# A change to a kernel

A Trainium2 kernel in raw Bass for eight cores. Each change is traced through the code before it is run; then its result is given, and at the end why.

## The inputs

From the reference program:

~~~python
kernel_name = 'mk_seq_preln_d1_jaxref_2048_6dfbfe'
def setup_inputs(seed: int = 0):
    np.random.seed(seed)
    _w = jnp.asarray
    def _L0_attn_setup():
        import jax, jax.numpy as jnp
        import numpy as np
        IN_FEATURES = 2048
        HEAD_NUM = 64
        D = IN_FEATURES // HEAD_NUM
        SCALE = float(np.sqrt(D))
        key = jax.random.key(seed)
        ks = jax.random.split(key, 9)
        F = IN_FEATURES
        x = jax.random.normal(ks[0], (4, 1024, F), dtype=jnp.float32)
        w = lambda k: jax.random.normal(k, (F, F), dtype=jnp.float32) * 0.02
        b = lambda k: jax.random.normal(k, (F,), dtype=jnp.float32) * 0.01
        return {'x': x, 'Wq': w(ks[1]), 'bq': b(ks[2]), 'Wk': w(ks[3]), 'bk': b(ks[4]), 'Wv': w(ks[5]), 'bv': b(ks[6]), 'Wo': w(ks[7]), 'bo': b(ks[8])}
    _L0_attn_in = _L0_attn_setup()
    def _L0_ffn_setup():
        import jax, jax.numpy as jnp
        import numpy as np
        DIM = 2048
        HID = 5632
        ZERO_POINT = 128.0
        def _qlinear(x, wq, scale):
            W = (wq.astype(jnp.float32) - ZERO_POINT) * scale[:, None]
            return jnp.einsum('bsd,hd->bsh', x, W)
        key = jax.random.key(seed)
        ks = jax.random.split(key, 7)
        B, S = (4, 2048)
        sg = jax.random.uniform(ks[1], (HID,)) * (0.02 / np.sqrt(DIM)) + 0.0001
        su = jax.random.uniform(ks[3], (HID,)) * (0.02 / np.sqrt(DIM)) + 0.0001
        sd = jax.random.uniform(ks[5], (DIM,)) * (0.02 / np.sqrt(HID)) + 0.0001
        return {'x': jax.random.normal(ks[0], (B, S, DIM), dtype=jnp.float32), 'wq_gate': jax.random.randint(ks[2], (HID, DIM), 0, 256, dtype=jnp.int32), 's_gate': sg, 'wq_up': jax.random.randint(ks[4], (HID, DIM), 0, 256, dtype=jnp.int32), 's_up': su, 'wq_down': jax.random.randint(ks[6], (DIM, HID), 0, 256, dtype=jnp.int32), 's_down': sd}
    _L0_ffn_in = _L0_ffn_setup()
    _d = {
        "L0_attn_x": _L0_attn_in["x"],
        "L0_attn_Wq": _L0_attn_in["Wq"],
        "L0_attn_bq": _L0_attn_in["bq"],
        "L0_attn_Wk": _L0_attn_in["Wk"],
        "L0_attn_bk": _L0_attn_in["bk"],
        "L0_attn_Wv": _L0_attn_in["Wv"],
        "L0_attn_bv": _L0_attn_in["bv"],
        "L0_attn_Wo": _L0_attn_in["Wo"],
        "L0_attn_bo": _L0_attn_in["bo"],
        "L0_ffn_wq_gate": _L0_ffn_in["wq_gate"],
        "L0_ffn_s_gate": _L0_ffn_in["s_gate"],
        "L0_ffn_wq_up": _L0_ffn_in["wq_up"],
        "L0_ffn_s_up": _L0_ffn_in["s_up"],
        "L0_ffn_wq_down": _L0_ffn_in["wq_down"],
        "L0_ffn_s_down": _L0_ffn_in["s_down"],
    }
    _x0 = _d["L0_attn_x"]
    _d["L0_attn_x"] = jax.random.normal(jax.random.fold_in(jax.random.key(seed), 1), (2, 4096, 2048), dtype=_x0.dtype)
    del _x0
    return _d
~~~

## The kernel

This version passes the check below. Parts that the changes do not touch are left out, as marked.

~~~python
import math
import numpy as np
import concourse.bass as bass
import concourse.mybir as mybir
from concourse.bass_utils import run_bass_kernel_spmd
F32 = mybir.dt.float32
BF16 = mybir.dt.bfloat16
I32 = mybir.dt.int32
AF = mybir.ActivationFunctionType
ALU = mybir.AluOpType
AX = mybir.AxisListType
D = 2048
HID = 5632
NH = 32
NP = 16
TB = 4096
TO = 1024
INVS = 1.0 / math.sqrt(32.0)
EPS = 1e-5
# ... lines 20 to 96 stand in the diff
    xb = nc.dram_tensor("xb", [TB, D], F32, kind="ExternalInput")
    wq = nc.dram_tensor("wq", [16, 128, D], F32, kind="ExternalInput")
    wk = nc.dram_tensor("wk", [16, 128, D], F32, kind="ExternalInput")
    wv = nc.dram_tensor("wv", [16, 128, D], F32, kind="ExternalInput")
    wo = nc.dram_tensor("wo", [4, 128, 16 * 512], F32, kind="ExternalInput")
# ... lines 102 to 113 left out
    featd = nc.dram_tensor("featd", [NP, 128, TO], BF16)
    wob = nc.dram_tensor("wob", [4, 128, 16 * 512], BF16)
    PB = 16512
    off = [PB]
    def alloc(name, shape, dtype, at=None):
        a = off[0] if at is None else at
        t = nc.alloc_sbuf_tensor_at(name, shape, dtype, offset=a)
        if at is None:
            per = mybir.dt.size(dtype)
            for s in shape[1:]:
                per *= s
            off[0] = a + ((per + 31) // 32) * 32
        return t
# ... lines 127 to 132 left out
    bks = alloc("bks", [128, 16], F32)
    bvs = alloc("bvs", [128, 16], F32)
# ... lines 135 to 141 left out
    stat = [alloc("stat0", [128, 24], F32), alloc("stat1", [128, 24], F32)]
    mv = [alloc("mv0", [128, 2], F32), alloc("mv1", [128, 2], F32)]
    rstd = [alloc("rstd0", [128, 1], F32), alloc("rstd1", [128, 1], F32)]
    negmr = [alloc("negmr0", [128, 1], F32), alloc("negmr1", [128, 1], F32)]
    nmean = [alloc("nmean0", [128, 1], F32), alloc("nmean1", [128, 1], F32)]
    lnv = [alloc("lnv0", [128, 1], F32), alloc("lnv1", [128, 1], F32)]
    sgc = alloc("sgc", [128, NHC], F32)
    suc = alloc("suc", [128, NHC], F32)
    epst = alloc("epst", [128, 1], F32)
    n128 = alloc("n128", [128, 1], F32)
    neg1 = alloc("neg1", [128, 1], F32)
    P_END = off[0]
    R1 = ((P_END + 63) // 64) * 64
    R2 = R1 + 32768
    R3 = R2 + 32768
    FL = R3 + 65536
    lnxT = alloc("lnxT", [128, 16 * TB], BF16, at=R1)
    off[0] = FL
    kk, vv, qq, pt, wb = [None] * 2, [None] * 2, [None] * 2, [None] * 2, [None] * 2
    VC = 64 + 32 * 192
    kk[0] = alloc("kk0", [128, TB], BF16)
    vv[0] = alloc("vv0", [128, VC], BF16)
    wb[0] = alloc("wb0", [128, D], BF16)
    wb[1] = alloc("wb1", [128, D], BF16)
    vts = [alloc("vts0", [128, 512], BF16), alloc("vts1", [128, 512], BF16)]
    sq = [alloc("sq0", [128, 512], BF16), alloc("sq1", [128, 512], BF16)]
    qq[0] = [alloc("qq00", [128, TO], BF16), alloc("qq01", [128, TO], BF16)]
    LA = off[0]
    kk[1] = alloc("kk1", [128, TB], BF16)
# ... lines 171 to 173 left out
    qq[1] = [alloc("qq10", [128, TO], BF16), alloc("qq11", [128, TO], BF16)]
    LB = off[0]
    avs = alloc("avs", [128, TO], F32)
# ... lines 177 to 188 stand in the diff
    owbf = [alloc("owbf0", [128, 16 * 512], BF16, at=R1),
            alloc("owbf1", [128, 16 * 512], BF16, at=R1 + 16384),
            alloc("owbf2", [128, 16 * 512], BF16, at=G1),
            alloc("owbf3", [128, 16 * 512], BF16, at=G1 + 16384)]
    ln2xT = alloc("ln2xT", [128, 16 * TO], BF16, at=R2)
    ln2st = [alloc("ln2st0", [128, D], BF16, at=LA + 24576),
             alloc("ln2st1", [128, D], BF16, at=LA + 28672)]
    bob = alloc("bob", [128, D], F32, at=LB)
    gub = alloc("gub", [128, GRP * TO], BF16, at=R1)
    wdbA = alloc("wdbA", [128, 4 * D], BF16, at=R1 + 16384)
    wdbB = alloc("wdbB", [128, 4 * D], BF16, at=G1)
    sdb = alloc("sdb", [128, D], F32, at=G1 + 16384)
    wdi = alloc("wdi", [128, D], I32, at=G1 + 24576)
    gsil = alloc("gsil", [128, TO], BF16, at=G1 + 32768)
    wgi = [alloc("wgi0", [128, D], I32, at=LA),
           alloc("wgi1", [128, D], I32, at=LA + 24576)]
    wui = [alloc("wui0", [128, D], I32, at=LA + 8192),
           alloc("wui1", [128, D], I32, at=LB)]
    wgb = alloc("wgb", [128, D], BF16, at=LA + 16384)
    wub = alloc("wub", [128, D], BF16, at=LA + 20480)
    assert G1 + 34816 <= LA and LA + 32768 <= LB and LB + 8192 <= 229344
    PSA = nc.alloc_psum_tensor("PSA", [128, 4096], F32)
    def bkf(b, n=1):
        return PSA[:, b * 512:(b + n) * 512]
    def bkb(b, n=1):
# ... lines 214 to 239 stand in the diff
        sem(n) for n in ("p_qk", "a_ex", "p_av", "v_av", "v_rc", "v_fn", "d_f", "d_ft"))
    d_wc, d_bo, v_bo, p_o, v_o = (sem(n) for n in ("d_wc", "d_bo", "v_bo", "p_o", "v_o"))
    d_res = [sem("d_res%d" % i) for i in range(8)]
    d_wo = [sem("d_wo%d" % i) for i in range(4)]
    w_st, w_ag, w_nm, b_lnv, b_rs, b_sh, b_ln, p_l2, v_l2, b_l2 = (
        sem(n) for n in ("w_st", "w_ag", "w_nm", "b_lnv", "b_rs", "b_sh", "b_ln", "p_l2", "v_l2", "b_l2"))
    d_sd, d_dn = sem("d_sd"), sem("d_dn")
    d_g = [sem("d_g0"), sem("d_g1")]
    d_u = [sem("d_u0"), sem("d_u1")]
    a_gw, a_uw, v_dw, p_g, p_u, a_si, v_gu, p_d, v_d, d_out = (
        sem(n) for n in ("a_gw", "a_uw", "v_dw", "p_g", "p_u", "a_si", "v_gu", "p_d", "v_d", "d_out"))
# ... lines 251 to 269 stand in the diff
            if w >= 1:
                for g in VORD[w][4:]:
                    turn_values(w, g)
                e.wait_ge(v_fn, 8 * w)
                e.dma_start(out=featd[w - 1], in_=fst[:, :]).then_inc(d_f, 16)
            if w + 1 < NP:
                for g in VORD[w + 1][:4]:
                    turn_values(w + 1, g)
        e.wait_ge(p_mm, NG)
        e.wait_ge(v_ev, EV0[NG])
        e.wait_ge(p_av, 32 * (NP - 1))
        for s in range(2):
            e.wait_ge(d_v[s], 16 * 4 * NP)
        e.wait_ge(d_f, 16 * (NP - 1))
        e.dma_start(out=fts3[:, 0:NP - 1, :],
                    in_=featd.ap().rearrange("a p t -> p a t")[:, 0:NP - 1, :]).then_inc(d_ft, 16)
        e.wait_ge(d_wc, 64)
        for f in range(4):
            e.dma_start(out=owbf[f][:, :], in_=wob[f]).then_inc(d_wo[f], 16)
        for i in range(8):
            e.dma_start(out=res[:, i * D:(i + 1) * D],
                        in_=xb[i * 128:(i + 1) * 128, :]).then_inc(d_res[i], 16)
        e.wait_ge(p_av, NB)
        e.wait_ge(a_ex, 2 * NB)
# ... lines 294 to 312 left out
            e.dma_start(out=out[i * 128:(i + 1) * 128, :],
                        in_=res[:, i * D:(i + 1) * D]).then_inc(d_out, 16)
        e.wait_ge(d_out, 128)
# ... lines 316 to 336 stand in the diff
                        (ldst[:, :], 0.0), (lds2[:, :], 0.0)):
            e.memset(t_, val).then_inc(g_set, 1)
        e.wait_ge(g_set, 8)
        for dst, src in ((ldst[0:16, 0:128], bq), (ldst[32:48, 0:128], bk), (ldst[64:80, 0:128], bv),
                         (lds2[0:44, 0:128], sg), (lds2[64:108, 0:128], su)):
            e.dma_start(out=dst, in_=src.ap().rearrange("(a c) -> a c", c=128)).then_inc(d_rows, 16)
        e.affine_select(out=identb[:, :], in_=identb[:, :], compare_op=ALU.not_equal, fill=1.0,
                        base=0, pattern=[[-1, 128]], channel_multiplier=1).then_inc(g_ident, 1)
        e.affine_select(out=identf[:, :], in_=identf[:, :], compare_op=ALU.not_equal, fill=1.0,
# ... lines 346 to 351 stand in the diff
                        base=0, pattern=[[-1, 64]], channel_multiplier=1).then_inc(g_ident, 1)
        e.wait_ge(g_ident, 4)
        for r in (0, 64):
            e.memset(onesd[r:r + 64, r:r + 64], 1.0).then_inc(g_set, 1)
            e.memset(onesd[r:r + 64, 64 - r:128 - r], 0.0).then_inc(g_set, 1)
            e.wait_ge(g_set, 10 + r // 32)
        e.memset(vv[0][:, :], 1.0).then_inc(g_one, 1)
# ... lines 359 to 368 stand in the diff
            if p + 1 < NP:
                load_weight(p + 1, "q")
            for x in range(10, 12):
# ... lines 372 to 380 stand in the diff
                    in_=bo.ap().unsqueeze(0).partition_broadcast(128)).then_inc(d_bo, 16)
        e.wait_ge(p_o, 32)
        e.dma_start(out=sdb[:, :],
                    in_=sd.ap().unsqueeze(0).partition_broadcast(128)).then_inc(d_sd, 16)
    def vector(e):
        def half(p, h, g):
            r, c = (g // 4) * 64, h * 2048 + (g % 4) * 512
            return kk[p % 2][r:r + 64, c:c + 512]
        def empty(p, w, i):
            n = GIX[(p, w, i)]
            ps = bkf(BANK[n])
            e.wait_ge(p_mm, n + 1)
            if w == "q":
                for h in range(2):
                    for r in (0, 64):
                        e.tensor_scalar(out=qq[p % 2][h][r:r + 64, i * 512:(i + 1) * 512],
                                        in0=ps[h * 64:(h + 1) * 64, :],
                                        scalar1=bqs[h * 64:(h + 1) * 64, p:p + 1], scalar2=INVS,
                                        op0=ALU.add, op1=ALU.mult).then_inc(v_ev, 1)
            elif w == "k":
                for h in range(2):
                    e.tensor_scalar(out=half(p, h, i), in0=ps[h * 64:(h + 1) * 64, :],
                                    scalar1=bks[h * 64:(h + 1) * 64, p:p + 1], scalar2=None,
                                    op0=ALU.add).then_inc(v_ev, 1)
            elif w == "v":
                s, k = VORD[p].index(i) % 2, 4 * p + VORD[p].index(i) // 2
                if k >= 1:
                    e.wait_ge(d_v[s], 16 * k)
# ... lines 409 to 418 stand in the diff
                    e.reduce_max(out=kmx[:, :], in_=kq8, axis=AX.X).then_inc(v_mx, 1)
                    e.reduce_max(out=qmx[:, :], in_=kq4, axis=AX.X).then_inc(v_mx, 1)
                    e.wait_ge(v_mx, 2 * p + 2)
                    if p >= 1:
                        e.wait_ge(v_ev, EV0[GIX[(p - 1, "t", 0)] + 1])
                    e.tensor_tensor(out=nprod[:, :], in0=kmx[:, :], in1=qmx[:, :],
                                    op=ALU.mult).then_inc(v_pr, 1)
            else:
                e.wait_ge(v_pr, p + 1)
                if p >= 1:
                    e.wait_ge(a_nl, p)
# ... lines 430 to 468 stand in the diff
                e.wait_ge(v_fn, 4 * d)
            e.tensor_copy(out=avs[:, :], in_=bkf(4, 2)).then_inc(v_av, 1)
        def divide(d, k):
# ... lines 472 to 480 left out
            if p == NP - 1:
# ... lines 482 to 486 left out
            e.tensor_tensor(out=dst, in0=avs[f0:f0 + 64, c:c + 256], in1=r,
                            op=ALU.mult).then_inc(v_fn, 1)
        for b in range(NB):
# ... lines 490 to 492 left out
            for (p, kind, i) in ENDS[b]:
                empty(p, kind, i)
# ... lines 495 to 509 left out
        for qt in range(8):
            s = qt % 2
            e.wait_ge(v_bo, qt + 1)
            for fob in range(4):
                r = res[:, qt * D + fob * 512:qt * D + (fob + 1) * 512]
                e.wait_ge(p_o, 4 * qt + fob + 1)
                e.scalar_tensor_tensor(out=r, in0=bkf(fob), scalar=0.0, in1=r, op0=ALU.add,
# ... lines 517 to 520 left out
                e.bn_stats(out=stat[s][:, 6 * fob:6 * fob + 6], in_=r).then_inc(w_st, 1)
# ... lines 522 to 525 left out
            e.bn_aggr(out=mv[s][:, :], in_=stat[s][:, :]).then_inc(w_ag, 1)
# ... lines 527 to 529 left out
            e.tensor_scalar(out=nmean[s][:, :], in0=mv[s][:, 0:1], scalar1=-1.0, scalar2=None,
                            op0=ALU.mult).then_inc(w_nm, 1)
# ... lines 532 to 537 left out
        for gi, grp in enumerate(GROUPS):
            for jj, hc in enumerate(grp):
# ... lines 540 to 545 left out
                e.scalar_tensor_tensor(out=(wdbA if jj < 4 else wdbB)[:, wslot:wslot + D],
                                       in0=wdi[:, :], scalar=-128.0, in1=sdb[:, :], op0=ALU.add,
                                       op1=ALU.mult).then_inc(v_dw, 1)
                e.wait_ge(p_u, hc + 1)
                e.wait_ge(a_si, hc + 1)
                e.scalar_tensor_tensor(out=gub[:, jj * 1024:(jj + 1) * 1024], in0=bkf(2, 2),
                                       scalar=suc[:, hc:hc + 1], in1=gsil[:, :], op0=ALU.mult,
                                       op1=ALU.mult).then_inc(v_gu, 1)
            for it in range(16):
# ... lines 555 to 559 left out
                e.scalar_tensor_tensor(out=r, in0=bkf(4 if it % 2 == 0 else 6, 2), scalar=0.0,
                                       in1=r, op0=ALU.add, op1=ALU.add).then_inc(v_d, 1)
    def scalar(e):
        def bias(p):
            e.wait_ge(v_ev, EV0[GIX[(p, "t", 0)] + 1])
            if p >= 1:
                e.wait_ge(a_nr, p)
            e.activation(out=nlog[:, :], in_=nbig[:, :], func=AF.Ln, bias=0.0,
                         scale=1.0).then_inc(a_nl, 1)
# ... lines 569 to 571 left out
            e.activation(out=nroot[:, :], in_=nlog[:, :], func=AF.Exp, bias=0.0,
                         scale=0.5).then_inc(a_nr, 1)
# ... lines 574 to 576 left out
            e.activation(out=biasB[p % 2][:, :], in_=nroot[:, :], func=AF.Identity, bias=neg1[:, :],
                         scale=-1.0).then_inc(a_bb, 1)
        e.wait_ge(p_rows, 2)
        e.activation(out=bqs[:, :], in_=bkf(0)[:, 0:16], func=AF.Copy, bias=0.0,
                     scale=INVS).then_inc(a_cols, 1)
        for dst, src in ((bks, bkf(0)[:, 32:48]), (bvs, bkf(0)[:, 64:80]), (sgc, bkf(2)[:, 0:NHC]),
                         (suc, bkf(2)[:, 64:64 + NHC])):
# ... lines 584 to 615 stand in the diff
            if x == 0:
                e.wait_ge(a_bb, w + 1)
            for qh in range(2):
# ... lines 619 to 622 left out
                e.activation(out=pt[b % 2][:, qh * TO:(qh + 1) * TO], in_=bkf(2 * qh, 2), func=AF.Exp,
                             bias=biasB[w % 2][:, x // 16:x // 16 + 1], scale=1.0).then_inc(a_ex, 1)
            if x == 31 and w + 1 < NP:
                bias(w + 1)
        def gate_weight(hc):
# ... lines 628 to 630 left out
            e.activation(out=wgb[:, :], in_=wgi[hc % 2][:, :], func=AF.Identity, bias=n128[:, :],
                         scale=1.0).then_inc(a_gw, 1)
        def up_weight(hc):
# ... lines 634 to 636 left out
            e.activation(out=wub[:, :], in_=wui[hc % 2][:, :], func=AF.Identity, bias=n128[:, :],
                         scale=1.0).then_inc(a_uw, 1)
        def keep2(qt):
            e.wait_ge(p_l2, 2 * qt + 2)
            e.copy(out=ln2x3[:, 8:16, qt * 128:(qt + 1) * 128],
                   in_=bkb(7).rearrange("p (c t) -> p c t", t=128)).then_inc(b_l2, 1)
        for qt in range(8):
# ... lines 644 to 647 left out
            e.activation(out=lnv[s][:, :], in_=mv[s][:, 1:2], func=AF.Ln, bias=epst[:, :],
                         scale=1.0).then_inc(b_lnv, 1)
# ... lines 650 to 652 left out
            e.activation(out=rstd[s][:, :], in_=lnv[s][:, :], func=AF.Exp, bias=0.0,
                         scale=-0.5).then_inc(b_rs, 1)
            e.wait_ge(b_rs, qt + 1)
            e.wait_ge(w_nm, qt + 1)
            e.activation(out=negmr[s][:, :], in_=nmean[s][:, :], func=AF.Identity, bias=0.0,
                         scale=rstd[s][:, :]).then_inc(b_sh, 1)
# ... lines 659 to 661 left out
            e.activation(out=ln2st[s][:, :], in_=res[:, qt * D:(qt + 1) * D], func=AF.Identity,
                         bias=negmr[s][:, :], scale=rstd[s][:, :]).then_inc(b_ln, 1)
# ... lines 664 to 669 left out
        for hc in range(NHC):
# ... lines 671 to 676 left out
            e.activation(out=gsil[:, :], in_=bkf(0, 2), func=AF.Silu, bias=0.0,
                         scale=sgc[:, hc:hc + 1]).then_inc(a_si, 1)
    def tensor(e):
        e.wait_ge(g_ident, 2)
        e.wait_ge(d_rows, 80)
        e.transpose(bkf(0)[:, 0:128], ldst[:, :], identf[:, :]).then_inc(p_rows, 1)
        e.transpose(bkf(2)[:, 0:128], lds2[:, :], identf[:, :]).then_inc(p_rows, 1)
# ... lines 684 to 693 stand in the diff
                e.wait_ge(g_set, 12)
            e.matmul(ps, onesd[:, :], sq[x % 2][:, :], start=True, stop=True).then_inc(p_mm, 1)
        def swap(p):
            ps = group(p, "t", 0)
            e.wait_ge(v_pr, p + 1)
# ... lines 699 to 716 stand in the diff
                        if step == fi and s == "t":
# ... lines 718 to 734 stand in the diff
        part = None
        for tt in range(32):
            e.wait_ge(a_ln, tt + 1)
            if tt == 0:
                e.wait_ge(a_cols, 5)
            if tt >= 2:
                e.wait_ge(v_lt, tt - 1)
                e.wait_ge(a_lt, tt - 1)
            for hf in range(2):
                for j in range(8):
                    fi = 8 * hf + j
                    t = e.transpose(bkb(2 * (tt % 2) + hf)[:, j * 128:(j + 1) * 128],
# ... lines 747 to 757 stand in the diff
            if b == 0:
# ... lines 759 to 766 stand in the diff
                for th in range(2):
                    r = 64 * th
                    c = h * 2048 + j * 128
                    t = e.matmul(bkf(2 * qh + th), kk[w % 2][r:r + 64, c:c + 128],
# ... lines 771 to 773 left out
        def weighted(b):
            w, x = b // 32, b % 32
            h, j = x // 16, x % 16
            e.wait_ge(a_ex, 2 * b + 2)
            if h == 0 and j % 4 == 0:
# ... lines 779 to 784 stand in the diff
                c = 192 * (j + 16 * th) + 128 * h
                for qh in range(2):
                    t = e.matmul(bkf(4 + qh), vv[w % 2][:, c:c + 128],
# ... lines 788 to 794 stand in the diff
                weighted(b - 1)
            go(part, target(b) - (target(b - 1) if b >= 1 else 0))
        weighted(NB - 1)
        def project(qt, fob, fi):
            return e.matmul(bkf(fob), featsT[:, fi * TO + qt * 128:fi * TO + (qt + 1) * 128],
                            owbf[fob][:, fi * 512:(fi + 1) * 512], start=(fi == 0), stop=(fi == 15))
        def turn2(qt):
# ... lines 802 to 805 left out
            for hf in range(2):
                for j in range(8):
                    fi = 8 * hf + j
                    t = e.transpose(bkb(6 + hf)[:, j * 128:(j + 1) * 128],
                                    ln2st[qt % 2][:, fi * 128:(fi + 1) * 128], identb[:, :])
                t.then_inc(p_l2, 1)
        e.wait_ge(d_ft, 16)
        e.wait_ge(a_ex, 2 * NB)
        e.wait_ge(v_ev, EV0[NG])
        for fi in range(15):
            for fob in range(4):
                if fi == 0:
                    e.wait_ge(d_wo[fob], 16)
                project(0, fob, fi)
# ... lines 820 to 822 left out
        for qt in range(1, 8):
            e.wait_ge(v_fn, 4 * (NH - 1) + qt // 2 + 1)
            for fob in range(4):
                e.wait_ge(v_o, 4 * (qt - 1) + fob + 1)
                for fi in range(16):
                    t = project(qt, fob, fi)
                t.then_inc(p_o, 1)
            turn2(qt - 1)
        def gate(hc, nh):
            for fi in range(16):
                t = e.matmul(bkf(nh), wgb[:, fi * 128:(fi + 1) * 128],
                             ln2xT[:, fi * TO + nh * 512:fi * TO + (nh + 1) * 512],
                             start=(fi == 0), stop=(fi == 15))
            return t
        def up(hc, nh):
            for fi in range(16):
                t = e.matmul(bkf(2 + nh), wub[:, fi * 128:(fi + 1) * 128],
                             ln2xT[:, fi * TO + nh * 512:fi * TO + (nh + 1) * 512],
                             start=(fi == 0), stop=(fi == 15))
# ... lines 842 to 854 left out
        for gi, grp in enumerate(GROUPS):
            for jj, hc in enumerate(grp):
                if hc == 0:
                    continue
# ... lines 859 to 866 left out
            for it in range(16):
# ... lines 868 to 871 left out
                for jj in range(len(grp)):
# ... lines 873 to 876 left out
                    for nh in range(2):
                        c0 = (jj % 4) * D + fh * 1024 + nh * 512
                        t = e.matmul(bkf(pb + nh),
# ... lines 880 to 890 left out
def prep_inputs(L0_attn_x, L0_attn_Wq, L0_attn_bq, L0_attn_Wk, L0_attn_bk,
# ... lines 892 to 899 left out
    shared = {
        "wq": slab16(L0_attn_Wq), "wk": slab16(L0_attn_Wk), "wv": slab16(L0_attn_Wv),
        "wo": c(wo_.transpose(2, 1, 0, 3).reshape(4, 128, 16 * 512)),
# ... lines 903 to 914 left out
    for core in range(8):
        b, q = core // 4, core % 4
        m = dict(shared)
        m["xb"] = c(np.roll(x[b], -TO * q, axis=0))
        in_maps.append(m)
    return in_maps
def kernel(**inputs):
# ... lines 922 to 925 left out
    return np.concatenate(outs, axis=0).reshape(2, TB, D)
~~~

## The check

Each version is built for the chip and then run in the instruction-level simulator with its race detector on. The run must end, and the outputs must be finite and agree with the reference within bounds. A version can fail by a data race, a semaphore race, a deadlock, NaN or inf, wrong values, a read of memory that it has not written, or a refusal by the build. The simulator fills memory that was never written with NaN and refuses most reads of bytes that still belong to an earlier tile. The race detector takes semaphore waits and drains, with what follows from them, as order. Queue order serves between TensorE's matmuls and transposes, except in the row-tile case below; on another engine it does not order a compute instruction's write after an earlier compute instruction's read, whatever the distance. It also counts as data races, when nothing orders them, two engines on one PSUM bank and 32-partition quadrant, reads included; two matmuls from different row tiles of one tiling mode into one bank and quadrant; and two Pool instructions in which different Q7 cores both read or both write the same 16 partitions, the cores being counted from each operand's start partition. A wait on an engine's compute instruction covers its earlier compute instructions. Most reads of SBUF or PSUM bytes last written under another tensor's name are refused, padding included.

## Change 1, to the kernel above

~~~diff
--- before.py
+++ after.py
@@ -20,77 +20,91 @@
 NHC = 44
 GRP = 8
 NB = 32 * NP
-NORM0 = [8, 9, 10, 11, 0, 4, 1, 5, 2, 6, 3, 7]
-ORDER0 = [
-    [("q", 0, ()), ("k", 0, ()), ("v", 0, ())],
-    [("q", 1, ()), ("k", 1, ()), ("v", 1, ())],
-    [("k", 2, ((5, 8), (11, 9))), ("v", 2, ())],
-    [("k", 3, ((5, 10), (11, 11))), ("v", 3, ())],
-    [("k", 4, ()), ("v", 4, ())],
-    [("k", 5, ()), ("v", 5, ((5, 0), (11, 4)))],
-    [("k", 6, ()), ("v", 6, ((5, 1), (11, 5)))],
-    [("k", 7, ()), ("v", 7, ((2, 2), (6, 6), (10, 3), (14, 7))), ("t", 0, ())],
+LATE = 64
+def later(p):
+    return [(p, "q", 0, ()), (p, "q", 1, ()), (p, "k", 0, ()), (p, "k", 1, ()),
+            (p, "k", 2, ((5, 8), (11, 9))), (p, "k", 3, ()), (p, "k", 4, ((5, 10), (11, 11))),
+            (p, "k", 5, ()), (p, "k", 6, ((5, 0), (11, 4))), (p, "k", 7, ((5, 1), (11, 5))),
+            (p, "v", 0, ((5, 2), (11, 6))), (p, "v", 4, ((5, 3), (11, 7))), (p, "v", 1, ((8, "t"),)),
+            (p, "v", 5, ()), (p, "v", 2, ()), (p, "v", 6, ()), (p, "v", 3, ()), (p, "v", 7, ())]
+PARTS = [
+    [(0, "q", 0, ()), (0, "k", 0, ()), (0, "v", 0, ()), (1, "k", 0, ())],
+    [(0, "q", 1, ()), (0, "k", 1, ()), (0, "v", 1, ()), (1, "k", 1, ())],
+    [(0, "k", 2, ((8, 8),)), (0, "v", 2, ((8, 9),)), (1, "k", 2, ((8, 10),))],
+    [(0, "k", 3, ((8, 11),)), (0, "v", 3, ()), (1, "k", 3, ())],
+    [(0, "k", 4, ()), (0, "v", 4, ()), (1, "k", 4, ())],
+    [(0, "k", 5, ((8, 0),)), (0, "v", 5, ((8, 4),)), (1, "k", 5, ())],
+    [(0, "k", 6, ((8, 1),)), (0, "v", 6, ((8, 5),)), (1, "k", 6, ())],
+    [(0, "k", 7, ((5, 2), (11, 6))), (1, "k", 7, ((14, 3),)), (0, "v", 7, ((2, 7), (11, "t")))],
 ]
-ORDER1 = [("q", 0, ()), ("q", 1, ()), ("k", 0, ()), ("k", 1, ()), ("k", 2, ((5, 8), (11, 9))),
-          ("k", 3, ()), ("k", 4, ((5, 10), (11, 11))), ("k", 5, ()), ("k", 6, ((5, 0), (11, 4))),
-          ("k", 7, ((5, 1), (11, 5))), ("v", 0, ((5, 2), (11, 6))), ("v", 4, ((5, 3), (11, 7))),
-          ("v", 1, ((8, "t"),)), ("v", 5, ()), ("v", 2, ()), ("v", 6, ()), ("v", 3, ()), ("v", 7, ())]
-VORD = [[i for part in ORDER0 for (w, i, _) in part if w == "v"]] + \
-       [[i for (w, i, _) in ORDER1 if w == "v"]] * (NP - 1)
-SIZE = {"q": 16, "k": 16, "v": 16, "t": 1}
+STREAM = [(1, "q", 0, ((3, 0), (7, 4), (11, 1))), (1, "q", 1, ((3, 5), (7, 2), (11, 6))),
+          (1, "v", 0, ((3, 3), (7, 7), (11, 8))), (1, "v", 4, ((3, 9), (7, 10), (11, 11))),
+          (1, "v", 1, ((8, "t"),)), (1, "v", 5, ()), (1, "v", 2, ()), (1, "v", 6, ()),
+          (1, "v", 3, ()), (1, "v", 7, ())]
+STREAM += [g for p in range(2, NP) for g in later(p)]
+MAIN = [g for part in PARTS for g in part] + STREAM
+VORD = [[i for (p, w, i, _) in MAIN if (p, w) == (x, "v")] for x in range(NP)]
+NORM = [[s for part in PARTS for (_, _, _, sides) in part for (_, s) in sides if s != "t"]]
+NORM += [[s for (p, _, _, sides) in STREAM for (_, s) in sides if s != "t" and p == x] for x in range(1, NP)]
 EVAC = {"q": 4, "k": 2, "v": 1, "n": 1, "t": 1}
-LATE = 64
-def side(i):
-    return ("t", 0) if i == "t" else ("n", i)
-GR, BANK, PREV, last, main = [], [], [], {6: None, 7: None}, 0
-for _p in range(NP):
-    for (_w, _i, _sides) in ([g for part in ORDER0 for g in part] if _p == 0 else ORDER1):
-        for (_x, _bank) in [(side(s), 7 - main % 2) for (_, s) in _sides] + [((_w, _i), 6 + main % 2)]:
-            PREV.append(last[_bank])
-            last[_bank] = len(GR)
-            GR.append((_p,) + _x)
-            BANK.append(_bank)
-        main += 1
+HEADN = sum(len(part) for part in PARTS)
+def side(p, w, i):
+    p = 0 if (p, w) == (1, "k") else p
+    return (p, "t", 0) if i == "t" else (p, "n", i)
+GR, BANK, PREV, last = [], [], [], {4: None, 5: None, 6: None, 7: None}
+for _m, (_p, _w, _i, _sides) in enumerate(MAIN):
+    _b, _o = (4 + _m % 4, 4 + (_m + 2) % 4) if _m < HEADN else (6 + _m % 2, 7 - _m % 2)
+    for (_x, _bank) in [(side(_p, _w, s), _o) for (_, s) in _sides] + [((_p, _w, _i), _b)]:
+        PREV.append(last[_bank])
+        last[_bank] = len(GR)
+        GR.append(_x)
+        BANK.append(_bank)
 GIX = {g: n for n, g in enumerate(GR)}
-EV0 = [0]
-for (_, _w, _) in GR:
-    EV0.append(EV0[-1] + EVAC[_w])
 NG = len(GR)
+ON_ACT = [(p, w) in ((0, "v"), (1, "k")) for (p, w, _) in GR]
+EV0, EA0 = [0], [0]
+for (_, _w, _), _a in zip(GR, ON_ACT):
+    EV0.append(EV0[-1] + (0 if _a else EVAC[_w]))
+    EA0.append(EA0[-1] + (EVAC[_w] if _a else 0))
+HEADG = len([1 for part in PARTS for g in part for _ in (g,) + g[3]])
 def matmuls(order):
-    return sum(SIZE[w] + len(sides) for (w, _, sides) in order)
-PER = matmuls(ORDER1)
+    return sum(16 + len(sides) for (_, _, _, sides) in order)
+FIRST, PER = matmuls(STREAM[:10]) - LATE, matmuls(later(2))
 def target(b):
     w, x = b // 32, b % 32
     if w == 0:
-        return ((PER - LATE) * (x + 1) + 31) // 32
+        return (FIRST * (x + 1) + 31) // 32
     if w == NP - 1:
-        return (NP - 1) * PER - LATE + min(LATE, 10 * (x + 1))
-    return w * PER - LATE + (PER * (x + 1) + 31) // 32
+        return FIRST + (w - 1) * PER + min(LATE, 10 * (x + 1))
+    return FIRST + (w - 1) * PER + (PER * (x + 1) + 31) // 32
+def quota(tt):
+    if tt < 4:
+        return 0
+    g = tt // 4 - 1
+    return sum(matmuls(o) for o in PARTS[:g]) + (matmuls(PARTS[g]) * (tt % 4 + 1) + 3) // 4
 def ends(order, done_by, slots):
     out = [[] for _ in range(slots)]
     done = x = 0
     for (p, w, i, sides) in order:
-        for k in range(SIZE[w]):
+        for k in range(16):
             for (s, j) in sides:
                 if s == k:
                     done += 1
                     while done_by(x) < done:
                         x += 1
-                    out[x].append((p,) + side(j))
+                    out[x].append(side(p, w, j))
             done += 1
             while done_by(x) < done:
                 x += 1
         out[x].append((p, w, i))
     return out
-def quota0(tt):
-    if tt < 4:
-        return 0
-    g = tt // 4 - 1
-    return sum(matmuls(o) for o in ORDER0[:g]) + (matmuls(ORDER0[g]) * (tt % 4 + 1) + 3) // 4
-ENDS = ends([(p, w, i, s) for p in range(1, NP) for (w, i, s) in ORDER1], target, NB)
-ENDS0 = ends([(0, w, i, s) for o in ORDER0[:7] for (w, i, s) in o], quota0, 32)
+ENDS = ends(STREAM, target, NB)
+ENDS0 = ends([g for o in PARTS[:7] for g in o], quota, 32)
 assert all(b % 32 <= 30 for b in range(NB) for g in ENDS[b] if g[1] == "t")
 LASTG = [GIX[(p, w, i)] for p in range(NP) for (w, i) in (("q", 1), ("k", 7), ("v", 7))]
+XBUF = [g % 6 for g in range(24)] + [0, 1, 4, 5] + [0, 1, 0, 1]
+XPREV = [max([h for h in range(g) if XBUF[h] == XBUF[g]], default=None) for g in range(32)]
+XTURN = [XBUF[:g + 1].count(XBUF[g]) for g in range(32)]
 GROUPS = [list(range(g0, min(g0 + GRP, NHC))) for g0 in range(0, NHC, GRP)]
 def build():
     nc = bass.Bass("TRN2", target_bir_lowering=False)
@@ -177,12 +191,13 @@
     rcp = alloc("rcp", [128, 512], F32)
     fst = alloc("fst", [128, TO], BF16)
     assert off[0] <= 229344, off[0]
-    xst = [alloc("xst%d" % i, [128, D], F32, at=LA + 8192 * i) for i in range(3)]
-    lnst = [alloc("lnst%d" % i, [128, D], BF16, at=LA + 24576 + 4096 * i) for i in range(2)]
-    assert LA + 32768 <= LB
+    XAT = [LA + 8192, LA + 16384, R1 + 98304, R1 + 106496, R1 + 114688, R1 + 122880]
+    xst = [alloc("xst%d" % i, [128, D], F32, at=a) for i, a in enumerate(XAT)]
+    lnst = [alloc("lnst0", [128, D], BF16, at=LA + 24576), alloc("lnst1", [128, D], BF16, at=LA + 28800)]
+    ldst = alloc("ldst", [128, 128], F32, at=LA + 28800)
+    lds2 = alloc("lds2", [128, 128], F32, at=LA + 29312)
     wv0 = alloc("wv0", [128, D], BF16, at=LB)
-    ldst = alloc("ldst", [128, 128], F32, at=LB + 4096)
-    lds2 = alloc("lds2", [128, 128], F32, at=LB + 4096 + 512)
+    wk1 = alloc("wk1", [128, D], BF16, at=LB + 4096)
     G1 = FL
     featsT = alloc("featsT", [128, 16 * TO], BF16, at=R2)
     res = alloc("res", [128, 8 * D], F32, at=R3)
@@ -214,26 +229,33 @@
         return PSA[:, b * 512:(b + n) * 512].bitcast(BF16)
     ln2x3 = ln2xT.ap().rearrange("p (c t) -> p c t", t=TO)
     fts3 = featsT.ap().rearrange("p (a t) -> p a t", t=TO)
-    lnx4 = lnxT.ap().rearrange("p (c t) -> p c t", t=TB)
+    lnx4 = lnxT.ap().rearrange("p (g c t) -> p g c t", g=8, t=512)
     vch = [t[:, 64:VC].rearrange("p (c x) -> p c x", x=192) for t in vv]
     kq8 = kqm[:, 0:8].rearrange("p (h g) -> p h g", g=4)
     kq4 = kqm[:, 8:12].rearrange("p (h g) -> p h g", g=2)
+    WBUF = {0: wb[0], 1: wb[1], 2: wv0, 3: wb[0], 4: wk1}
     def weight(p, w):
         n = 3 * p + "qkv".index(w)
-        return (wb[0], wb[1], wv0)[n] if n < 3 else wb[(n - 3) % 2]
+        return WBUF[n] if n in WBUF else wb[n % 2]
     def wload(p, w):
         n = 3 * p + "qkv".index(w)
-        return d_w[n % 3], 16 * (n // 3 + 1)
+        return d_w[n % 5], 16 * (n // 5 + 1)
+    def emptied(e, n):
+        if ON_ACT[n]:
+            e.wait_ge(a_ev, EA0[n + 1])
+        else:
+            e.wait_ge(v_ev, EV0[n + 1])
     from contextlib import ExitStack
     ctx = ExitStack()
     def sem(name):
         return ctx.enter_context(nc.semaphore(name))
     g_set, g_ident, d_rows, p_rows, a_cols = (sem(n) for n in ("g_set", "g_ident", "d_rows", "p_rows", "a_cols"))
-    d_x = [sem("d_x0"), sem("d_x1"), sem("d_x2")]
-    v_st, v_ag, a_lnv, a_rs, v_nm, a_ln = (sem(n) for n in ("v_st", "v_ag", "a_lnv", "a_rs", "v_nm", "a_ln"))
+    d_x = [sem("d_x%d" % i) for i in range(6)]
+    v_st, v_ag, v_nm, a_lnv, a_rs, a_sh, a_ln = (
+        sem(n) for n in ("v_st", "v_ag", "v_nm", "a_lnv", "a_rs", "a_sh", "a_ln"))
     p_lt, v_lt, a_lt = sem("p_lt"), sem("v_lt"), sem("a_lt")
-    d_w = [sem("d_w0"), sem("d_w1"), sem("d_w2")]
-    p_mm, v_ev, g_sq, g_one = sem("p_mm"), sem("v_ev"), sem("g_sq"), sem("g_one")
+    d_w = [sem("d_w%d" % i) for i in range(5)]
+    p_mm, v_ev, a_ev, g_sq, g_one = sem("p_mm"), sem("v_ev"), sem("a_ev"), sem("g_sq"), sem("g_one")
     d_v = [sem("d_v0"), sem("d_v1")]
     v_mx, v_pr, a_nl, a_nr, a_bb = (sem(n) for n in ("v_mx", "v_pr", "a_nl", "a_nr", "a_bb"))
     p_qk, a_ex, p_av, v_av, v_rc, v_fn, d_f, d_ft = (
@@ -251,19 +273,20 @@
     def sync(e):
         def turn_values(p, g):
             n, s = GIX[(p, "v", g)], VORD[p].index(g) % 2
-            e.wait_ge(v_ev, EV0[n + 1])
+            emptied(e, n)
             if g == VORD[p][0]:
                 e.wait_ge(g_one, min(p, 1) + 1)
             e.dma_start_transpose(out=vch[p % 2][:, 4 * g:4 * g + 4, 0:128],
                                   in_=vts[s][:, :]).then_inc(d_v[s], 16)
         turned = 0
         for g in range(32):
-            if g >= 3:
-                e.wait_ge(a_ln, g - 2)
-            e.dma_start(out=xst[g % 3][:, :], in_=xb[g * 128:(g + 1) * 128, :]).then_inc(d_x[g % 3], 16)
-            if g >= 11 and g % 4 == 3:
+            while turned < 8 and XPREV[g] is not None and 4 * turned + 9 <= XPREV[g]:
                 turn_values(0, turned)
                 turned += 1
+            if XPREV[g] is not None:
+                e.wait_ge(a_ln, XPREV[g] + 1)
+            e.dma_start(out=xst[XBUF[g]][:, :],
+                        in_=xb[g * 128:(g + 1) * 128, :]).then_inc(d_x[XBUF[g]], 16)
         for g in range(turned, 8):
             turn_values(0, g)
         for w in range(NP):
@@ -316,21 +339,27 @@
     def gpsimd(e):
         def load_weight(p, w):
             n = 3 * p + "qkv".index(w)
-            if n >= 3:
-                e.wait_ge(p_mm, LASTG[n - 2 if n >= 5 else n - 3] + 1)
+            if n == 3:
+                e.wait_ge(p_mm, LASTG[0] + 1)
+            elif n == 5:
+                e.wait_ge(p_mm, LASTG[1] + 1)
+            elif n == 6:
+                e.wait_ge(p_mm, LASTG[3] + 1)
+            elif n >= 7:
+                e.wait_ge(p_mm, LASTG[n - 2] + 1)
             e.dma_start(out=weight(p, w)[:, :], in_=WT[w][p]).then_inc(wload(p, w)[0], 16)
         def square(p, x):
-            i = NORM0[x]
+            i = NORM[p][x]
             if i < 8:
-                e.wait_ge(v_ev, EV0[GIX[(p, "k", i % 4 + 4)] + 1])
+                emptied(e, GIX[(p, "k", i % 4 + 4)])
                 src_ = kk[p % 2][:, (i // 4) * 2048 + (i % 4) * 512:(i // 4) * 2048 + (i % 4 + 1) * 512]
             else:
-                e.wait_ge(v_ev, EV0[GIX[(p, "q", i % 2)] + 1])
+                emptied(e, GIX[(p, "q", i % 2)])
                 src_ = qq[p % 2][(i - 8) // 2][:, (i % 2) * 512:(i % 2 + 1) * 512]
             if x >= 2:
-                e.wait_ge(p_mm, GIX[(p, "n", NORM0[x - 2])] + 1)
+                e.wait_ge(p_mm, GIX[(p, "n", NORM[p][x - 2])] + 1)
             elif p >= 1:
-                e.wait_ge(p_mm, GIX[(p - 1, "n", NORM0[x + 10])] + 1)
+                e.wait_ge(p_mm, GIX[(p - 1, "n", NORM[p - 1][x + 10])] + 1)
             e.tensor_tensor(out=sq[x % 2][:, :], in0=src_, in1=src_, op=ALU.mult).then_inc(g_sq, 1)
         for t_, val in ((identb[:, :], 0.0), (identf[:, :], 0.0), (swapf[:, :], 0.0),
                         (epst[:, :], EPS), (n128[:, :], -128.0), (neg1[:, :], -1.0),
@@ -346,6 +375,7 @@
                         base=0, pattern=[[-1, 128]], channel_multiplier=1).then_inc(g_ident, 1)
         for w in "qkv":
             load_weight(0, w)
+        load_weight(1, "k")
         e.affine_select(out=swapf[:, 0:64], in_=swapf[:, 0:64], compare_op=ALU.not_equal, fill=1.0,
                         base=-64, pattern=[[-1, 64]], channel_multiplier=1).then_inc(g_ident, 1)
         e.affine_select(out=swapf[:, 64:128], in_=swapf[:, 64:128], compare_op=ALU.not_equal, fill=1.0,
@@ -359,10 +389,14 @@
         load_weight(1, "q")
         for x in range(12):
             square(0, x)
-        load_weight(1, "k")
+        load_weight(1, "v")
         e.wait_ge(p_lt, 64)
         e.memset(vv[1][:, :], 1.0).then_inc(g_one, 1)
-        for p in range(1, NP):
+        for x in range(12):
+            square(1, x)
+        for w in "qk":
+            load_weight(2, w)
+        for p in range(2, NP):
             load_weight(p, "v")
             for x in range(10):
                 square(p, x)
@@ -372,9 +406,9 @@
                 square(p, x)
             if p + 1 < NP:
                 load_weight(p + 1, "k")
-            if p <= 4:
-                e.dma_start(out=wob[p - 1].rearrange("p (a b) -> p a b", b=D),
-                            in_=wo[p - 1].rearrange("p (a b) -> p a b", b=D)).then_inc(d_wc, 16)
+            if p <= 5:
+                e.dma_start(out=wob[p - 2].rearrange("p (a b) -> p a b", b=D),
+                            in_=wo[p - 2].rearrange("p (a b) -> p a b", b=D)).then_inc(d_wc, 16)
         e.wait_ge(v_fn, 4 * NH)
         e.wait_ge(d_f, 16 * (NP - 1))
         e.dma_start(out=bob[:, :],
@@ -409,10 +443,10 @@
                 e.tensor_scalar(out=vts[s][:, :], in0=ps, scalar1=bvs[:, p:p + 1], scalar2=None,
                                 op0=ALU.add).then_inc(v_ev, 1)
             elif w == "n":
-                if i == NORM0[0] and p >= 1:
+                if i == NORM[p][0] and p >= 1:
                     e.wait_ge(v_mx, 2 * p)
                 e.reduce_max(out=kqm[:, i:i + 1], in_=ps, axis=AX.X).then_inc(v_ev, 1)
-                if i == NORM0[11]:
+                if i == NORM[p][11]:
                     e.wait_ge(v_ev, EV0[n + 1])
                     if p >= 1:
                         e.wait_ge(v_pr, p)
@@ -430,39 +464,38 @@
                 e.tensor_tensor(out=nbig[:, :], in0=ps[:, 0:2], in1=nprod[:, :],
                                 op=ALU.max).then_inc(v_ev, 1)
         for s in range(34):
+            k = s % 2
             if s < 32:
-                e.wait_ge(d_x[s % 3], 16 * (s // 3 + 1))
+                e.wait_ge(d_x[XBUF[s]], 16 * XTURN[s])
                 if s >= 2:
                     e.wait_ge(v_ag, s - 1)
                 for i in range(4):
-                    e.bn_stats(out=stat[s % 2][:, 6 * i:6 * i + 6],
-                               in_=xst[s % 3][:, 512 * i:512 * (i + 1)]).then_inc(v_st, 1)
+                    e.bn_stats(out=stat[k][:, 6 * i:6 * i + 6],
+                               in_=xst[XBUF[s]][:, 512 * i:512 * (i + 1)]).then_inc(v_st, 1)
                 e.wait_ge(v_st, 4 * (s + 1))
                 if s >= 2:
                     e.wait_ge(a_lnv, s - 1)
                     e.wait_ge(v_nm, s - 1)
-                e.bn_aggr(out=mv[s % 2][:, :], in_=stat[s % 2][:, :]).then_inc(v_ag, 1)
-            if 1 <= s <= 32:
-                g = s - 1
-                e.wait_ge(a_rs, g + 1)
-                e.wait_ge(v_ag, g + 1)
-                if g >= 2:
-                    e.wait_ge(a_ln, g - 1)
-                e.scalar_tensor_tensor(out=negmr[g % 2][:, :], in0=mv[g % 2][:, 0:1], scalar=-1.0,
-                                       in1=rstd[g % 2][:, :], op0=ALU.mult,
-                                       op1=ALU.mult).then_inc(v_nm, 1)
+                e.bn_aggr(out=mv[k][:, :], in_=stat[k][:, :]).then_inc(v_ag, 1)
+                e.wait_ge(v_ag, s + 1)
+                if s >= 2:
+                    e.wait_ge(a_sh, s - 1)
+                e.tensor_scalar(out=nmean[k][:, :], in0=mv[k][:, 0:1], scalar1=-1.0, scalar2=None,
+                                op0=ALU.mult).then_inc(v_nm, 1)
             if s >= 2:
                 g = s - 2
                 e.wait_ge(p_lt, 2 * g + 1)
-                e.tensor_copy(out=lnx4[:, 0:8, g * 128:(g + 1) * 128],
+                e.tensor_copy(out=lnx4[:, g // 4, 0:8, (g % 4) * 128:(g % 4 + 1) * 128],
                               in_=bkb(2 * (g % 2)).rearrange("p (c t) -> p c t", t=128)).then_inc(v_lt, 1)
                 if g == 3:
                     e.wait_ge(a_cols, 5)
                 if g >= 1:
-                    for (p, w, i) in ENDS0[g - 1]:
-                        empty(p, w, i)
-        for (p, w, i) in ENDS0[31] + GR[GIX[(0, "k", 7)]:GIX[(0, "t", 0)] + 1]:
-            empty(p, w, i)
+                    for x in ENDS0[g - 1]:
+                        if not ON_ACT[GIX[x]]:
+                            empty(*x)
+        for x in ENDS0[31] + GR[GIX[(0, "n", 2)]:HEADG]:
+            if not ON_ACT[GIX[x]]:
+                empty(*x)
         def copy_out(d):
             e.wait_ge(p_av, 16 * (d + 1))
             if d >= 1:
@@ -584,32 +617,56 @@
             e.copy(out=dst[:, :], in_=src).then_inc(a_cols, 1)
         e.wait_ge(a_cols, 5)
         e.wait_ge(g_set, 8)
-        for s in range(34):
+        def empty(p, w, i):
+            n = GIX[(p, w, i)]
+            ps = bkf(BANK[n])
+            e.wait_ge(p_mm, n + 1)
+            if w == "v":
+                s, k = VORD[p].index(i) % 2, 4 * p + VORD[p].index(i) // 2
+                if k >= 1:
+                    e.wait_ge(d_v[s], 16 * k)
+                e.activation(out=vts[s][:, :], in_=ps, func=AF.Identity, bias=bvs[:, p:p + 1],
+                             scale=1.0).then_inc(a_ev, 1)
+            else:
+                for h in range(2):
+                    r, c = (i // 4) * 64, h * 2048 + (i % 4) * 512
+                    e.activation(out=kk[p % 2][r:r + 64, c:c + 512], in_=ps[h * 64:(h + 1) * 64, :],
+                                 func=AF.Identity, bias=bks[h * 64:(h + 1) * 64, p:p + 1],
+                                 scale=1.0).then_inc(a_ev, 1)
+        for s in range(33):
+            k = s % 2
             if s < 32:
                 e.wait_ge(v_ag, s + 1)
                 if s >= 2:
                     e.wait_ge(a_rs, s - 1)
-                e.activation(out=lnv[s % 2][:, :], in_=mv[s % 2][:, 1:2], func=AF.Ln, bias=epst[:, :],
+                e.activation(out=lnv[k][:, :], in_=mv[k][:, 1:2], func=AF.Ln, bias=epst[:, :],
                              scale=1.0).then_inc(a_lnv, 1)
                 e.wait_ge(a_lnv, s + 1)
                 if s >= 2:
-                    e.wait_ge(v_nm, s - 1)
                     e.wait_ge(a_ln, s - 1)
-                e.activation(out=rstd[s % 2][:, :], in_=lnv[s % 2][:, :], func=AF.Exp, bias=0.0,
+                e.activation(out=rstd[k][:, :], in_=lnv[k][:, :], func=AF.Exp, bias=0.0,
                              scale=-0.5).then_inc(a_rs, 1)
-            if 1 <= s <= 32:
+                e.wait_ge(a_rs, s + 1)
+                e.wait_ge(v_nm, s + 1)
+                e.activation(out=negmr[k][:, :], in_=nmean[k][:, :], func=AF.Identity, bias=0.0,
+                             scale=rstd[k][:, :]).then_inc(a_sh, 1)
+                e.wait_ge(a_sh, s + 1)
+                if s >= 2:
+                    e.wait_ge(p_lt, 2 * (s - 1))
+                e.activation(out=lnst[k][:, :], in_=xst[XBUF[s]][:, :], func=AF.Identity,
+                             bias=negmr[k][:, :], scale=rstd[k][:, :]).then_inc(a_ln, 1)
+            if s >= 1:
                 g = s - 1
-                e.wait_ge(v_nm, g + 1)
-                e.wait_ge(a_rs, g + 1)
-                if g >= 2:
-                    e.wait_ge(p_lt, 2 * (g - 1))
-                e.activation(out=lnst[g % 2][:, :], in_=xst[g % 3][:, :], func=AF.Identity,
-                             bias=negmr[g % 2][:, :], scale=rstd[g % 2][:, :]).then_inc(a_ln, 1)
-            if s >= 2:
-                g = s - 2
                 e.wait_ge(p_lt, 2 * g + 2)
-                e.copy(out=lnx4[:, 8:16, g * 128:(g + 1) * 128],
+                e.copy(out=lnx4[:, g // 4, 8:16, (g % 4) * 128:(g % 4 + 1) * 128],
                        in_=bkb(2 * (g % 2) + 1).rearrange("p (c t) -> p c t", t=128)).then_inc(a_lt, 1)
+                if g >= 1:
+                    for x in ENDS0[g - 1]:
+                        if ON_ACT[GIX[x]]:
+                            empty(*x)
+        for x in ENDS0[31] + GR[GIX[(0, "n", 2)]:HEADG]:
+            if ON_ACT[GIX[x]]:
+                empty(*x)
         bias(0)
         for b in range(NB):
             w, x = b // 32, b % 32
@@ -684,10 +741,10 @@
         def group(p, w, i):
             n = GIX[(p, w, i)]
             if PREV[n] is not None:
-                e.wait_ge(v_ev, EV0[PREV[n] + 1])
+                emptied(e, PREV[n])
             return bkf(BANK[n])
         def norm(p, i):
-            x = NORM0.index(i)
+            x = NORM[p].index(i)
             ps = group(p, "n", i)
             e.wait_ge(g_sq, 12 * p + x + 1)
             if p == 0 and x == 0:
@@ -699,18 +756,14 @@
             if p == 0:
                 e.wait_ge(g_ident, 4)
             e.matmul(ps[:, 0:2], swapf[:, :], nprod[:, :], start=True, stop=True).then_inc(p_mm, 1)
-        def produce(p, order):
-            for (w, i, sides) in order:
-                if w == "t":
-                    swap(p)
-                    yield
-                    continue
+        def produce(order, part):
+            for (p, w, i, sides) in order:
                 ps = group(p, w, i)
                 if i == 0:
                     e.wait_ge(*wload(p, w))
-                if p == 0:
-                    e.wait_ge(v_lt, 4 * (i + 1))
-                    e.wait_ge(a_lt, 4 * (i + 1))
+                if part is not None:
+                    e.wait_ge(v_lt, 4 * (part + 1))
+                    e.wait_ge(a_lt, 4 * (part + 1))
                 wt = weight(p, w)
                 for fi in range(16):
                     for (step, s) in sides:
@@ -718,17 +771,14 @@
                             swap(p)
                             yield
                         elif step == fi:
-                            norm(p, s)
+                            norm(0 if part is not None else p, s)
                             yield
-                    m = e.matmul(ps, wt[:, fi * 128:(fi + 1) * 128],
-                                 lnxT[:, fi * TB + i * 512:fi * TB + (i + 1) * 512],
+                    c = i * 8192 + fi * 512
+                    m = e.matmul(ps, wt[:, fi * 128:(fi + 1) * 128], lnxT[:, c:c + 512],
                                  start=(fi == 0), stop=(fi == 15))
                     if fi == 15:
                         m.then_inc(p_mm, 1)
                     yield
-        def produce_all():
-            for p in range(1, NP):
-                yield from produce(p, ORDER1)
         def go(gen, count):
             for _ in range(count):
                 next(gen, None)
@@ -747,11 +797,11 @@
                                     lnst[tt % 2][:, fi * 128:(fi + 1) * 128], identb[:, :])
                 t.then_inc(p_lt, 1)
             if tt >= 4:
-                g, k = tt // 4 - 1, tt % 4
-                if k == 0:
-                    part = produce(0, ORDER0[g])
-                go(part, quota0(tt) - quota0(tt - 1))
-        go(produce(0, ORDER0[7]), matmuls(ORDER0[7]))
+                g = tt // 4 - 1
+                if tt % 4 == 0:
+                    part = produce(PARTS[g], g)
+                go(part, quota(tt) - quota(tt - 1))
+        go(produce(PARTS[7], 7), matmuls(PARTS[7]))
         def scores(b):
             w, x = b // 32, b % 32
             h, j = x // 16, x % 16
@@ -759,8 +809,8 @@
                 e.wait_ge(v_lt, 32)
                 e.wait_ge(a_lt, 32)
             if x == 0:
-                e.wait_ge(v_ev, EV0[GIX[(w, "k", 7)] + 1])
-                e.wait_ge(v_ev, EV0[GIX[(w, "q", 1)] + 1])
+                emptied(e, GIX[(w, "k", 7)])
+                emptied(e, GIX[(w, "q", 1)])
             for qh in range(2):
                 if b >= 1:
                     e.wait_ge(a_ex, 2 * (b - 1) + qh + 1)
@@ -779,6 +829,9 @@
                 for g in (j // 4, 4 + j // 4):
                     k = VORD[w].index(g)
                     e.wait_ge(d_v[k % 2], 16 * (4 * w + k // 2 + 1))
+            if b == 0:
+                e.wait_ge(v_ev, EV0[HEADG])
+                e.wait_ge(a_ev, EA0[HEADG])
             if j == 0 and b >= 16:
                 e.wait_ge(v_av, b // 16)
             for th in range(2):
@@ -788,7 +841,7 @@
                                  pt[b % 2][:, qh * TO + th * 512:qh * TO + (th + 1) * 512],
                                  start=(j == 0 and th == 0), stop=(j == 15 and th == 1))
             t.then_inc(p_av, 1)
-        part = produce_all()
+        part = produce(STREAM, None)
         for b in range(NB):
             scores(b)
             if b >= 1:
~~~

### Trace

1. Hunks, in order.
- Schedule tables: `PARTS`, `STREAM`, `NORM`, `BANK`, `PREV`, `ON_ACT`, `EV0`/`EA0`, `quota`, `XBUF`/`XPREV`/`XTURN`. Pair 1's k groups move into the head, which now uses banks 4-7.
- Addresses: six `xst` buffers, two at LA+8192 and four in lnxT's last 32768 bytes; `lnst1` and `ldst` at LA+28800; `wk1` at LB+4096.
- lnxT becomes (g c t); there are five `d_w`, six `d_x`, and new `a_ev` and `a_sh`.
- Sync: x loads and the turning of values.
- Pool: weight waits, squares for pair 1, `wob` from p=2.
- Vector: `nmean` replaces `negmr`. ACT: `a_sh`, and evacuation of (0,v) and (1,k). TensorE: `emptied`, `produce`, and a wait at b==0.

2. Addresses. kk1 takes 8192 B and a vv of VC=6208 bf16 takes 12416. If the unseen lines 171-173 hold vv1 and two pt of 4096 B, qq1 starts at LA+28800 and LB is LA+32896. `lnst1` then covers qq1 exactly. `lnst0` ends at LA+28672 and `xst1` at LA+24576, so the staging buffers are disjoint whatever those lines hold. kk1 at LA..LA+8192 is free of staging, as the ACT evacuation of (1,k) in the head needs. avs, rcp and fst fill LB..LB+8192; `wv0` covers avs, `wk1` covers rcp and fst.

3. Can x staging clash with lnxT? A group is 16384 B, so buffers 2,3 lie in group 6 and 4,5 in group 7. Group 6 is first written at tile 24, group 7 at tile 28. `XBUF` last uses 2,3 at tiles 20,21 and 4,5 at tiles 26,27. The tile 24 copy waits `p_lt` 49, which follows `a_ln` 25, which follows `v_ag`: both readers are done. Tile 28 likewise follows `a_ln` 29. Tiles 24-31 rewrite both groups in full before `wait_ge(v_lt, 4 * (part + 1))` admits a reader.

4. Reloads: tile 6 waits `a_ln` 1; tile 26 (buffer 4) waits `a_ln` 23; tile 30 (buffer 0, after 28) waits `a_ln` 29. Vector's `bn_stats` reads come before `a_ln` through `v_ag`. `XTURN` gives buffer 0 seven turns (0,6,12,18,24,28,30), with one DMA in flight per semaphore.

5. Other overlaps. `ldst` is read by the transposes counted in `p_rows`; ACT waits `p_rows` 2 before its first `lnst1` write. vv1's memset covers xst0/xst1 and waits `p_lt` 64. qq1 is written by Vector after `p_mm` of a stream group, later on TensorE than every transpose; the Trainium skill's TensorE page has matmuls completing in program order. wk1 and wv0 are last read in the head, and rcp/avs are written only after `p_av` 16.

6. LayerNorm chain. At s, Vector overwrites `mv` after `a_lnv` s-1 and `v_nm` s-1, and `nmean` after `a_sh` s-1, the ACT read of tile s-2. ACT overwrites `rstd` and `negmr` after `a_ln` s-1, and `lnst` after `p_lt` 2(s-1), tile s-2. Same-engine reads wait `v_ag`, `a_lnv`, `a_rs`, `a_sh` at s+1. No read is left without its producer's semaphore.

7. Weights: n=3 to wb0 waits (0,q,1); n=5 to wb1 waits (0,k,7); n=6 to wb0 waits `LASTG[3]`, (1,q,1); n=7 to wb1 waits `LASTG[5]`, (1,v,7); n=8 waits `LASTG[6]`. Each names the buffer's previous user. `d_w[n % 5]` for n=5 asks for 32, after n=0 was consumed.

8. Evacuation counts. GR lists sides before their main, which is `produce`'s issue order, so `p_mm` n+1 fits. Vector and ACT walk the same lists filtered by `ON_ACT`. Part 7 begins with (0,n,2), where the tail slice starts; `HEADG` counts mains and sides, and (0,v,7) is last. ACT adds 2 for k and 1 for v, as `EVAC` has it.

9. Does a head group wait on a bank whose owner ended in the same tile slot? Such a wait would lock, since evacuation of slot x needs the transposes of tile x+1.
- Part 2 (51 steps, quota 13,26,39,51): norm 8 in slot 12 uses bank 6 after (0,v,1), slot 10. Norm 9 at step 26, slot 13, uses bank 7 after (1,k,1), slot 11. Norm 10 at step 43, slot 15, uses bank 4 after (0,k,2), slot 13. (1,k,2) starts in slot 14 on bank 6 after norm 8.
- Part 5 (50 steps): norm 0 uses bank 7 after (0,v,4), slot 22; norm 4 in slot 26 uses bank 4 after (1,k,4), slot 23; (1,k,5) starts in slot 26 after norm 0, slot 24.
- Part 6: norm 5 uses bank 7 after (1,k,5), slot 27.
- Part 7 runs after the tile loop, when both engines evacuate in list order with no further transposes.
No pair shares a slot.

10. Can sync block loads that ACT needs? Value t is turned once `4*turned+9 <= XPREV[g]`. Turn 0 precedes load 15: v0 ends in slot 6 and ACT empties it at s=8, needing tile 8, loaded. Turn 3 precedes load 26; v5, emptied at s=28, needs it for `d_v`. Turn 5 precedes load 31 and needs v5 at ACT s=28: slot 26, tile 28 loaded. The v evacuation at s=16 for v2 needs turn 0, already issued. This runs through.

11. Norm squares. NORM[0] is 8,9,10,11,0,4,1,5,2,6,3,7 and NORM[1] is 0,4,1,5,2,6,3,7,8,9,10,11. Norm 3 of pair 0 needs (0,k,7), which ended just before (1,k,7). Norm 0 of pair 1 reads kk1 after `emptied` on (1,k,4), whose `a_ev` count covers (1,k,0). Pool loads (1,v) and sets vv1 before `square(1, x)`, so no cycle forms. Later loads (2,q), (2,k) wait on groups whose weights are already in.

12. Stream pace: FIRST = 160+13-64 = 109. The swap of pair 1 is step 85, slot 24, within the assert. The remaining 64 steps are v2, v6, v3, v7, done about seven slots into w=1, before j=8. Pair 2 starts in w=1, after w=0's scores, so kk0 and qq0 are free. Several sides of (1,q,0) reuse bank 7, with norms at steps 4, 9, 14 in slots 0, 2, 4; `group` waits the earlier evacuation. Lines 490-492 are left out, so Vector's gate per slot is unseen.

13. Banks 4,5 pass from head groups to the weighted sums: `e.wait_ge(v_ev, EV0[HEADG])` and the `a_ev` line at b == 0 close it. Banks 0-3 pass by `v_lt` and `a_lt` 32. Scores of w=1 wait `a_ev` for (1,k,7).

14. Operands. ACT reads PSUM fp32 and writes bf16 SBUF from partitions 0 or 64 with a matching bias slice, which is legal. The index `i * 8192 + fi * 512` fits the (g c t) writes. `vts` passes from ACT to Vector through `d_v` 64.

15. Forecast: no fault was found. The riskiest access is the x staging inside lnxT, closed by `XPREV` with `p_lt` after `a_ln`; next is the four-bank head, closed by `emptied(e, PREV[n])`. What remains is unseen lines and a possible missed slot cycle.

Verdict before the run: it passes the check (chance of passing: 83 in 100).

### Result

The version passed the check. It also gave the right result on a Trainium2 chip.

## Why change 1 passed

A near version deadlocked:

~~~text
DeadlockException: Deadlock detected!
simulate(): machine quiescent with 5 timeline(s) still parked — deadlock:
  Core 0: PE waits for DVE, DVE waits for PE.
  Core 0: PE is stuck at I-9682 (EventSemaphore, just before kernel.py:752): v_ev (Sem127) is 12 and must be >= 13. DVE I-1755 (TensorReduce, kernel.py:448) would add 1, but comes 3 instructions after I-1752, where DVE is stuck; 683 more instructions would add to it.
  Core 0: DVE is stuck at I-1752 (EventSemaphore, just before kernel.py:488): p_lt (Sem118) is 26 and must be >= 27. PE I-9695 (Matmult, kernel.py:796) would add 1, but comes 13 instructions after I-9682, where PE is stuck; 37 more instructions would add to it.
[cut]
~~~

From that version to this one:

~~~diff
--- before.py
+++ after.py
@@ -31,9 +31,9 @@
     [(0, "q", 0, ()), (0, "k", 0, ()), (0, "v", 0, ()), (1, "k", 0, ())],
     [(0, "q", 1, ()), (0, "k", 1, ()), (0, "v", 1, ()), (1, "k", 1, ())],
-    [(0, "k", 2, ((5, 8), (11, 9))), (0, "v", 2, ()), (1, "k", 2, ())],
-    [(0, "k", 3, ((5, 10), (11, 11))), (0, "v", 3, ()), (1, "k", 3, ())],
+    [(0, "k", 2, ((8, 8),)), (0, "v", 2, ((8, 9),)), (1, "k", 2, ((8, 10),))],
+    [(0, "k", 3, ((8, 11),)), (0, "v", 3, ()), (1, "k", 3, ())],
     [(0, "k", 4, ()), (0, "v", 4, ()), (1, "k", 4, ())],
-    [(0, "k", 5, ((5, 0), (11, 4))), (0, "v", 5, ()), (1, "k", 5, ())],
-    [(0, "k", 6, ((5, 1), (11, 5))), (0, "v", 6, ()), (1, "k", 6, ())],
+    [(0, "k", 5, ((8, 0),)), (0, "v", 5, ((8, 4),)), (1, "k", 5, ())],
+    [(0, "k", 6, ((8, 1),)), (0, "v", 6, ((8, 5),)), (1, "k", 6, ())],
     [(0, "k", 7, ((5, 2), (11, 6))), (1, "k", 7, ((14, 3),)), (0, "v", 7, ((2, 7), (11, "t")))],
 ]
~~~

The tightest place is the head, where TensorE waits in `group` by `emptied(e, PREV[n])` for a bank that Vector or ACT empties one tile behind. Groups ending in slot x are in `ENDS0[x]`; for x below 31 Vector reaches them only after `e.wait_ge(p_lt, 2 * g + 1)` with g = x+1, and ACT only after `e.wait_ge(p_lt, 2 * g + 2)`, so TensorE must first issue tile x+1's transposes. A group whose `PREV` ends in its own slot therefore locks.

In the near version norms 8 and 9 both hung on `(0, "k", 2, ...)`, so both took bank 6. They fell on steps 6 and 13 of a 50-step part, whose first quota is 13: both in slot 12. The message fits exactly: v_ev 12 is parts 0 and 1 (6 each on Vector), 13 is norm 8; p_lt 26 is tile 12 done, 27 is tile 13.

Now `(0, "k", 2, ((8, 8),))` and `(0, "v", 2, ((8, 9),))` put them on banks 6 and 7, in slots 12 and 13, behind groups of slots 10 and 11. The earlier kernel kept `(5, 8), (11, 9)` safe because its part had 34 steps and a quota of 9: norm 9 came in slot 13. Part 7 still pairs norms 2 and 6, but Vector's tail has no `p_lt` wait.

The rule comes from the code; the message confirms it.

The trace in hindsight. The forecast was right. Step 9 decided it: it states that evacuation of slot x needs tile x+1 and recounts quotas 13, 26, 39, 51 with the right slots. It skips part 3; recounted, norm 11 (slot 16) follows `(0, "v", 2)` (slot 14), so its conclusion stands.

Step 12 is false in one number: "norms at steps 4, 9, 14 in slots 0, 2, 4". `target(3)` is (436 + 31) // 32 = 14, so step 14 falls in slot 3. Norm 1 still comes a slot after norm 4, so nothing changes.

Step 2 guesses the left-out allocations, and step 12 leaves Vector's gate per slot unseen. The run settles the doubt about a missed slot cycle and that gate for this schedule; the chip run also gave the right result.

To carry over. When extra groups enter a quota-paced schedule, list each group's slot and that of the previous user of its bank; where the evacuation waits on the producer's next tile, the two must not share a slot. Recompute the quota too, since a longer part can pull two formerly separate groups into one slot.
